# One more table moved from gathers to the one-hot matmul lookup, for the last batch tile only, with its product in a rotating work bank

A Trainium2 kernel in raw Bass, reviewed for correctness before it was run.

## The reference

~~~python
import numpy as np
import jax
import jax.numpy as jnp
def _softmax(x, axis=-1):
    return jax.nn.softmax(x, axis=axis)
def _gelu(x):
    return jax.nn.gelu(x, approximate=True)
def _silu(x):
    return jax.nn.silu(x)
def _sigmoid(x):
    return jax.nn.sigmoid(x)
def _layernorm(x, axis=-1, eps=1e-05):
    m = jnp.mean(x, axis=axis, keepdims=True)
    v = jnp.var(x, axis=axis, keepdims=True)
    return (x - m) / jnp.sqrt(v + eps)
def _scatter_add(tgt, idx, src, axis=0):
    return tgt.at[idx].add(src)
def _segment_sum(src, seg, n):
    return jax.ops.segment_sum(src, seg, n)
kernel_name = 'mk_dlrm_tower_d1_rec_r8_993cc0'
def setup_inputs(seed: int=0):
    np.random.seed(seed)
    _w = jnp.asarray
    def _rec_inputs():
        import jax
        import jax.numpy as jnp
        _tk = jax.random.key(seed)
        ids = jnp.stack([jax.random.randint(jax.random.fold_in(_tk, 200 + f), (512,), 0, v, jnp.int32) for f, v in enumerate([1000, 1250, 125000, 1250, 1250, 1000, 12500, 1250, 12500, 12500, 12500, 1000, 1250, 1250, 1250, 12500, 1000, 1000, 1250, 1000, 1000, 1000, 1250, 12500, 12500, 1000])], axis=1)
        tbl_0 = 0.05 * jax.random.normal(jax.random.fold_in(_tk, 500 + 0), (1000, 128), jnp.float32)
        tbl_1 = 0.05 * jax.random.normal(jax.random.fold_in(_tk, 500 + 1), (1250, 128), jnp.float32)
        tbl_2 = 0.05 * jax.random.normal(jax.random.fold_in(_tk, 500 + 2), (125000, 128), jnp.float32)
        tbl_3 = 0.05 * jax.random.normal(jax.random.fold_in(_tk, 500 + 3), (1250, 128), jnp.float32)
        tbl_4 = 0.05 * jax.random.normal(jax.random.fold_in(_tk, 500 + 4), (1250, 128), jnp.float32)
        tbl_5 = 0.05 * jax.random.normal(jax.random.fold_in(_tk, 500 + 5), (1000, 128), jnp.float32)
        tbl_6 = 0.05 * jax.random.normal(jax.random.fold_in(_tk, 500 + 6), (12500, 128), jnp.float32)
        tbl_7 = 0.05 * jax.random.normal(jax.random.fold_in(_tk, 500 + 7), (1250, 128), jnp.float32)
        tbl_8 = 0.05 * jax.random.normal(jax.random.fold_in(_tk, 500 + 8), (12500, 128), jnp.float32)
        tbl_9 = 0.05 * jax.random.normal(jax.random.fold_in(_tk, 500 + 9), (12500, 128), jnp.float32)
        tbl_10 = 0.05 * jax.random.normal(jax.random.fold_in(_tk, 500 + 10), (12500, 128), jnp.float32)
        tbl_11 = 0.05 * jax.random.normal(jax.random.fold_in(_tk, 500 + 11), (1000, 128), jnp.float32)
        tbl_12 = 0.05 * jax.random.normal(jax.random.fold_in(_tk, 500 + 12), (1250, 128), jnp.float32)
        tbl_13 = 0.05 * jax.random.normal(jax.random.fold_in(_tk, 500 + 13), (1250, 128), jnp.float32)
        tbl_14 = 0.05 * jax.random.normal(jax.random.fold_in(_tk, 500 + 14), (1250, 128), jnp.float32)
        tbl_15 = 0.05 * jax.random.normal(jax.random.fold_in(_tk, 500 + 15), (12500, 128), jnp.float32)
        tbl_16 = 0.05 * jax.random.normal(jax.random.fold_in(_tk, 500 + 16), (1000, 128), jnp.float32)
        tbl_17 = 0.05 * jax.random.normal(jax.random.fold_in(_tk, 500 + 17), (1000, 128), jnp.float32)
        tbl_18 = 0.05 * jax.random.normal(jax.random.fold_in(_tk, 500 + 18), (1250, 128), jnp.float32)
        tbl_19 = 0.05 * jax.random.normal(jax.random.fold_in(_tk, 500 + 19), (1000, 128), jnp.float32)
        tbl_20 = 0.05 * jax.random.normal(jax.random.fold_in(_tk, 500 + 20), (1000, 128), jnp.float32)
        tbl_21 = 0.05 * jax.random.normal(jax.random.fold_in(_tk, 500 + 21), (1000, 128), jnp.float32)
        tbl_22 = 0.05 * jax.random.normal(jax.random.fold_in(_tk, 500 + 22), (1250, 128), jnp.float32)
        tbl_23 = 0.05 * jax.random.normal(jax.random.fold_in(_tk, 500 + 23), (12500, 128), jnp.float32)
        tbl_24 = 0.05 * jax.random.normal(jax.random.fold_in(_tk, 500 + 24), (12500, 128), jnp.float32)
        tbl_25 = 0.05 * jax.random.normal(jax.random.fold_in(_tk, 500 + 25), (1000, 128), jnp.float32)
        _rk = jax.random.fold_in(_tk, 7)
        r_dense_features = -0.000520686 + 1.00062 * jax.random.normal(jax.random.fold_in(_rk, 101), (512, 128), jnp.float32)
        W_top1 = 0.0405887 * jax.random.normal(jax.random.fold_in(_tk, 801), (607, 512), jnp.float32)
        W_top2 = 0.0441942 * jax.random.normal(jax.random.fold_in(_tk, 802), (512, 256), jnp.float32)
        W_top3 = 0.0625 * jax.random.normal(jax.random.fold_in(_tk, 803), (256, 1), jnp.float32)
        b_top1 = jnp.zeros((512,), jnp.float32)
        b_top2 = jnp.zeros((256,), jnp.float32)
        return (r_dense_features, ids, tbl_0, tbl_1, tbl_2, tbl_3, tbl_4, tbl_5, tbl_6, tbl_7, tbl_8, tbl_9, tbl_10, tbl_11, tbl_12, tbl_13, tbl_14, tbl_15, tbl_16, tbl_17, tbl_18, tbl_19, tbl_20, tbl_21, tbl_22, tbl_23, tbl_24, tbl_25, W_top1, b_top1, W_top2, b_top2, W_top3)
    r_dense_features, ids, tbl_0, tbl_1, tbl_2, tbl_3, tbl_4, tbl_5, tbl_6, tbl_7, tbl_8, tbl_9, tbl_10, tbl_11, tbl_12, tbl_13, tbl_14, tbl_15, tbl_16, tbl_17, tbl_18, tbl_19, tbl_20, tbl_21, tbl_22, tbl_23, tbl_24, tbl_25, W_top1, b_top1, W_top2, b_top2, W_top3 = _rec_inputs()
    def _L0_rec_setup():
        import jax, jax.numpy as jnp
        import numpy as np
        F = 26
        N = F + 1
        _TRIU_I, _TRIU_J = np.triu_indices(N, k=1)
        key = jax.random.key(seed)
        k1, k2 = jax.random.split(key)
        B, D = (2048, 128)
        dense_features = jax.random.normal(k1, (B, D), dtype=jnp.float32)
        sparse_features = jax.random.normal(k2, (B, F, D), dtype=jnp.float32)
        return {'dense_features': dense_features, 'sparse_features': sparse_features}
    _L0_rec_all = _L0_rec_setup()
    _L0_rec_in = {k: v for k, v in _L0_rec_all.items() if k in ()}
    del _L0_rec_all
    return {'r_dense_features': r_dense_features, 'ids': ids, 'tbl_0': tbl_0, 'tbl_1': tbl_1, 'tbl_2': tbl_2, 'tbl_3': tbl_3, 'tbl_4': tbl_4, 'tbl_5': tbl_5, 'tbl_6': tbl_6, 'tbl_7': tbl_7, 'tbl_8': tbl_8, 'tbl_9': tbl_9, 'tbl_10': tbl_10, 'tbl_11': tbl_11, 'tbl_12': tbl_12, 'tbl_13': tbl_13, 'tbl_14': tbl_14, 'tbl_15': tbl_15, 'tbl_16': tbl_16, 'tbl_17': tbl_17, 'tbl_18': tbl_18, 'tbl_19': tbl_19, 'tbl_20': tbl_20, 'tbl_21': tbl_21, 'tbl_22': tbl_22, 'tbl_23': tbl_23, 'tbl_24': tbl_24, 'tbl_25': tbl_25, 'W_top1': W_top1, 'b_top1': b_top1, 'W_top2': W_top2, 'b_top2': b_top2, 'W_top3': W_top3}
def reference(r_dense_features, ids, tbl_0, tbl_1, tbl_2, tbl_3, tbl_4, tbl_5, tbl_6, tbl_7, tbl_8, tbl_9, tbl_10, tbl_11, tbl_12, tbl_13, tbl_14, tbl_15, tbl_16, tbl_17, tbl_18, tbl_19, tbl_20, tbl_21, tbl_22, tbl_23, tbl_24, tbl_25, W_top1, b_top1, W_top2, b_top2, W_top3):
    import jax
    import jax.numpy as jnp
    def _L0_rec_ref(dense_features, sparse_features):
        import jax, jax.numpy as jnp
        import numpy as np
        F = 26
        N = F + 1
        _TRIU_I, _TRIU_J = np.triu_indices(N, k=1)
        combined = jnp.concatenate([dense_features[:, None, :], sparse_features], axis=1)
        interactions = jnp.einsum('bnd,bmd->bnm', combined, combined)
        interactions_flat = interactions[:, _TRIU_I, _TRIU_J]
        return jnp.concatenate([dense_features, interactions_flat], axis=1)
    e = jnp.stack([tbl_0[ids[:, 0]], tbl_1[ids[:, 1]], tbl_2[ids[:, 2]], tbl_3[ids[:, 3]], tbl_4[ids[:, 4]], tbl_5[ids[:, 5]], tbl_6[ids[:, 6]], tbl_7[ids[:, 7]], tbl_8[ids[:, 8]], tbl_9[ids[:, 9]], tbl_10[ids[:, 10]], tbl_11[ids[:, 11]], tbl_12[ids[:, 12]], tbl_13[ids[:, 13]], tbl_14[ids[:, 14]], tbl_15[ids[:, 15]], tbl_16[ids[:, 16]], tbl_17[ids[:, 17]], tbl_18[ids[:, 18]], tbl_19[ids[:, 19]], tbl_20[ids[:, 20]], tbl_21[ids[:, 21]], tbl_22[ids[:, 22]], tbl_23[ids[:, 23]], tbl_24[ids[:, 24]], tbl_25[ids[:, 25]]], axis=1)
    z = _L0_rec_ref(r_dense_features, e)
    z = z.reshape(z.shape[0], -1)
    h = jnp.concatenate([z, r_dense_features], axis=1)
    h = jnp.maximum(h @ W_top1 + b_top1, 0.0)
    h = jnp.maximum(h @ W_top2 + b_top2, 0.0)
    y = h @ W_top3
    return y
_drawn_inputs = setup_inputs
def setup_inputs(seed=0):
    import zlib
    import numpy as np
    out = dict(_drawn_inputs(seed))
    spreads = {'b_top1': (0.0, 0.1), 'b_top2': (0.0, 0.1)}
    factors = {}
    for name, (base, spread) in spreads.items():
        noise = np.random.default_rng([zlib.crc32(name.encode()), seed]).standard_normal(out[name].shape)
        drawn = base * np.exp(spread * noise) if base else spread * noise
        out[name] = jnp.asarray(drawn.astype(out[name].dtype))
    for name, factor in factors.items():
        out[name] = (out[name] * factor).astype(out[name].dtype)
    return out
~~~

## The kernel before

This version passed the check below.

~~~python
from contextlib import ExitStack
import concourse.bass as bass
from concourse import mybir
F32 = mybir.dt.float32
F32R = mybir.dt.float32r
I32 = mybir.dt.int32
ALU = mybir.AluOpType
ACT = mybir.ActivationFunctionType
P = 128
LOOKUP = [0, 16, 17, 19, 20, 21, 25]
ACT_CHUNKS = 1
BANK = 512
SLOTS = 32
PACK = P // SLOTS
NCH = 3
WARM = 10
def chunk_blocks(n_features):
    blocks, at = [], 0
    for c in range(0, n_features - 1, NCH):
        blocks.append((c, c + 1, at, n_features - 1 - c))
        at += n_features - 1 - c
    return blocks, at
def gather_groups(n_tables):
    groups = []
    for f in range(n_tables):
        if f in LOOKUP:
            continue
        if groups and groups[-1][-1] == f - 1 and len(groups[-1]) < BANK // P:
            groups[-1].append(f)
        else:
            groups.append([f])
    return sorted(groups, key=lambda g: -len(g))
def steps(tiles, groups, lookups, gram_banks, spread_banks):
    order = []
    for o in range(lookups):
        order.append(("lookup", 0, o))
        if o == 0:
            order.append(("inputs", 0, 0))
        if 2 <= o < groups + 2:
            order.append(("group", 0, o - 2))
    order += [("group", 0, g) for g in range(lookups - 2, groups)]
    for t in range(tiles):
        last = t == tiles - 1
        more = [("group", t + 1, g) for g in range(groups)] if not last else []
        if t == 0:
            order += [more.pop(0)]
        elif not last:
            order += [("layer2", t - 1, m) for m in range(2)]
        order += [("gram", t, q) for q in range(gram_banks // 2)]
        if t and not last:
            order.append(("layer3", t - 1, 0))
        order += [("gram", t, q) for q in range(gram_banks // 2, gram_banks)]
        if not last:
            order.append(("dense", t, 0))
        order += [("spread", t, b) for b in range(spread_banks)]
        order += more[:1]
        order += [("pairs", t, h) for h in range(2)]
        order += more[1:3]
        more = more[3:]
        order += [("layer1", t, h) for h in range(2)]
        if t + 1 < tiles - 1:
            order += more
        elif not last:
            order += more[:-2]
            order += [("layer2", t, m) for m in range(2)] + [more[-2]]
            order += [("layer3", t, 0), ("dense", t + 1, 0), more[-1]]
    order += [("layer2", tiles - 1, m) for m in range(2)] + [("layer3", tiles - 1, 0)]
    return order
def build(nc, dense, ids, lookup_ids, tables, W1, W1_pairs, b1, W2, b2, W3, out):
    B, D = dense.shape
    NF = len(tables)
    N = NF + 1
    TILES = B // P
    PACKS = P // PACK
    PAIRS = N * (N - 1) // 2
    BLOCKS, CH = chunk_blocks(N)
    H1, H2 = W1.shape[1], W2.shape[1]
    K1, K2 = H1 // P, H2 // P
    GROUPS = gather_groups(NF)
    NG = len(GROUPS)
    GATHERED = [f for g in GROUPS for f in g]
    COL = {f: i for i, f in enumerate(GATHERED)}
    NL = len(LOOKUP)
    ROWS = tables[LOOKUP[0]].shape[0]
    RCH = -(-ROWS // P)
    VCH = RCH - ACT_CHUNKS
    RP = ROWS // RCH
    WORK = 4
    RING = 3
    CBANK = BANK // P
    GR = P - SLOTS + N - 1
    GB = PACKS // CBANK
    BANKS_OF_BLOCKS = [[0, 7], [1, 6], [2, 5, 8], [3, 4]]
    STEPS = steps(TILES, NG, NL, GB, len(BANKS_OF_BLOCKS))
    COPIED_BY = {"gram": ["VA"] * GB, "spread": ["V", "A"] * 2, "pairs": ["V", "A"], "layer2": ["V", "A"],
                 "layer3": ["A"]}
    work = [(what, t, i) for what, t, i in STEPS if what in COPIED_BY]
    NC = K1 + K2 + K2
    assert N % NCH == 0 and CH <= P and K1 == 4 and RP * RCH == ROWS and PACKS == SLOTS and K2 == 2
    with ExitStack() as ctx:
        def sb(name, shape, dt):
            return ctx.enter_context(nc.sbuf_tensor(name, shape, dt))
        def banks(name, n):
            return [ctx.enter_context(nc.psum_tensor(f"{name}{i}", [P, BANK], F32)) for i in range(n)]
        def sem(name):
            return ctx.enter_context(nc.semaphore(name))
        ident = sb("ident", [P, P], F32)
        idx = sb("idx", [P, TILES, NF], I32)
        emb = sb("emb", [P, 2, len(GATHERED), D], F32)
        dense_sb = sb("dense_sb", [P, TILES, D], F32)
        xt = sb("xt", [P, B, SLOTS], F32)
        dense_t = sb("dense_t", [P, B], F32)
        minus_row_i = sb("minus_row_i", [P, RCH], I32)
        minus_row = sb("minus_row", [P, RCH], F32)
        apart = sb("apart", [RP, B], F32)
        want = sb("want", [RP, RING, B], I32)
        table = sb("table", [RP, RING, RCH * D], F32)
        part = [sb(f"part{k}", [RP, RING, RCH * D], F32R) for k in range(2)]
        hot = sb("hot", [RP, RING, RCH, B], F32R)
        gram = sb("gram", [P, N, PACKS], F32)
        z = sb("z", [NCH * PACKS, PACK, CH], F32)
        zt = sb("zt", [CH, NCH, P], F32)
        w1a = sb("w1a", [P, H1], F32)
        w1z = sb("w1z", [CH, NCH, H1], F32)
        w1d = sb("w1d", [P, H1], F32)
        w2 = sb("w2", [P, K1, H2], F32)
        small = sb("small", [NC, P], F32)
        cols = sb("cols", [P, NC], F32)
        h1 = sb("h1", [P, K1, P], F32)
        h2 = sb("h2", [P, K2, P], F32)
        y = sb("y", [1, B], F32)
        tr_ps = banks("tr_ps", 2)
        work_ps = banks("work_ps", WORK)
        mm_ps = banks("mm_ps", 2)
        b1_col, b2_col, w3_col = cols[:, 0:K1], cols[:, K1:K1 + K2], cols[:, K1 + K2:NC]
        s_idx = sem("s_idx")
        s_dense = sem("s_dense")
        s_small = sem("s_small")
        s_w1 = sem("s_w1")
        s_w1z = sem("s_w1z")
        s_w2 = sem("s_w2")
        s_out = sem("s_out")
        s_want = [sem(f"s_want{o}") for o in range(NL)]
        s_table = [sem(f"s_table{o}") for o in range(NL)]
        s_emb = [[sem(f"s_emb{t}_{g}") for g in range(NG)] for t in range(TILES)]
        s_zero = sem("s_zero")
        s_ident = sem("s_ident")
        s_iota = sem("s_iota")
        s_pad = sem("s_pad")
        s_minus_row = sem("s_minus_row")
        s_part0 = sem("s_part0")
        s_part1 = sem("s_part1")
        s_hot = sem("s_hot")
        s_hot_act = sem("s_hot_act")
        s_apart = sem("s_apart")
        s_w1sum = sem("s_w1sum")
        s_zero_col = sem("s_zero_col")
        s_look = sem("s_look")
        s_lcopy = sem("s_lcopy")
        s_tr = sem("s_tr")
        s_tra = sem("s_tra")
        s_work = sem("s_work")
        s_wv = sem("s_wv")
        s_wa = sem("s_wa")
        s_l1 = sem("s_l1")
        s_h1v = sem("s_h1v")
        s_h1a = sem("s_h1a")
        FIRST = 2
        def tr_use(t, g):
            return FIRST + t * NG + g
        def use(what, t, i):
            return work.index((what, t, i))
        def work_bank(what, t, i):
            return work_ps[use(what, t, i) % WORK]
        def copies(engine, u):
            return sum(engine in COPIED_BY[what][i] for what, _, i in work[:u + 1])
        def layer1_ps(m):
            return mm_ps[m // (K1 // 2)][:, m % (K1 // 2) * P:(m % (K1 // 2) + 1) * P]
        def gram_to_sb(copy, t, q, j):
            quad = slice(j * SLOTS, min((j + 1) * SLOTS, GR))
            src = work_bank("gram", t, q)[quad, :].rearrange("p (i n) -> p i n", i=CBANK)
            return copy(gram[quad, 0:N - 1, q * CBANK:(q + 1) * CBANK].rearrange("p c i -> p i c"),
                        src[:, :, j * (N - 1):(j + 1) * (N - 1)])
        def columns_to_z(copy, t, b):
            for i, block in enumerate(BANKS_OF_BLOCKS[b]):
                _, r, at, n = BLOCKS[block]
                src = work_bank("spread", t, b)[0:NCH * PACKS, i * P:(i + 1) * P].rearrange("p (j r) -> p j r", j=PACK)
                last = copy(z[:, :, at:at + n], src[:, :, r - 1:r - 1 + n])
            return last
        def pairs_to_zt(copy, t, h):
            n = PACK // 2
            src = work_bank("pairs", t, h)[0:CH, 0:n * NCH * PACKS]
            return copy(zt[:].rearrange("p k (q j) -> p j k q", j=PACK)[:, h * n:(h + 1) * n],
                        src.rearrange("p (j k q) -> p j k q", j=n, k=NCH))
        block = ctx.enter_context(nc.Block())
        @block.sync
        def _(sp):
            sp.dma_start(idx[:], ids.rearrange("(t p) f -> p t f", p=P)).then_inc(s_idx, 16)
            full = RP // 16 * 16
            def load_table(o):
                if o >= RING:
                    sp.wait_ge(s_part1, o - RING + 1)
                    sp.wait_ge(s_hot_act, (o - RING + 1) * ACT_CHUNKS)
                sp.dma_start(want[:, o % RING, :], lookup_ids[o].partition_broadcast(RP)).then_inc(s_want[o], 16)
                rows = tables[LOOKUP[o]].rearrange("(p c) d -> p (c d)", c=RCH)
                sp.dma_start(table[0:full, o % RING, :], rows[0:full]).then_inc(s_table[o], 16)
                sp.dma_start(table[full:RP, o % RING, :], rows[full:RP]).then_inc(s_table[o], 16)
            load_table(0)
            sp.dma_start(dense_sb[:], dense.rearrange("(t p) d -> p t d", p=P)).then_inc(s_dense, 16)
            sp.dma_start(small[0:K1, :], b1.rearrange("(k p) -> k p", p=P)).then_inc(s_small, 16)
            sp.dma_start(small[K1:K1 + K2, :], b2.rearrange("(k p) -> k p", p=P)).then_inc(s_small, 16)
            sp.dma_start(small[K1 + K2:NC, :], W3.rearrange("(k p) o -> k (p o)", p=P)).then_inc(s_small, 16)
            for o in range(1, NL):
                load_table(o)
            sp.dma_start(w1a[:], W1[0:D, :]).then_inc(s_w1, 16)
            sp.dma_start(w1d[:], W1[D + PAIRS:2 * D + PAIRS, :]).then_inc(s_w1, 16)
            sp.dma_start(w1z[:], W1_pairs.rearrange("k p n -> p k n")).then_inc(s_w1z, 16)
            sp.dma_start(w2[:], W2.rearrange("(k p) n -> p k n", p=P)).then_inc(s_w2, 16)
            sp.wait_ge(s_wa, copies("A", len(work) - 1))
            sp.dma_start(out.rearrange("b o -> o b"), y[:]).then_inc(s_out, 16)
            sp.wait_ge(s_out, 16)
        @block.gpsimd
        def _(pool):
            nc.gpsimd.memset(ident[:], 0.0).then_inc(s_zero, 1)
            nc.gpsimd.iota(minus_row_i[:], pattern=[[-1, RCH]], base=0, channel_multiplier=-RCH).then_inc(s_iota, 1)
            pool.wait_ge(s_zero, 1)
            nc.gpsimd.affine_select(out=ident[:], in_=ident[:], compare_op=ALU.not_equal, fill=1.0, base=0,
                                    pattern=[[-1, P]], channel_multiplier=1).then_inc(s_ident, 1)
            pool.wait_ge(s_idx, 16)
            for t in range(TILES):
                for g, group in enumerate(GROUPS):
                    if t >= 2:
                        pool.wait_ge(s_tr, tr_use(t - 2, g) + 1)
                    for f in group:
                        nc.gpsimd.indirect_dma_start(
                            out=emb[:, t % 2, COL[f], :], out_offset=None, in_=tables[f],
                            in_offset=bass.IndirectOffsetOnAxis(ap=idx[:, t, f:f + 1], axis=0),
                        ).then_inc(s_emb[t][g], 16)
        @block.tensor
        def _(pe):
            def warm():
                pe.wait_ge(s_ident, 1)
                for _ in range(WARM):
                    nc.tensor.matmul(work_ps[0][:, 0:P], ident[:], ident[:], start=True, stop=True)
            def inputs():
                pe.wait_ge(s_dense, 16)
                for t in range(TILES):
                    last = nc.tensor.transpose(tr_ps[0][:, t * P:(t + 1) * P], dense_sb[:, t, :], ident[:])
                last.then_inc(s_tr, 1)
                pe.wait_ge(s_small, 48)
                nc.tensor.transpose(tr_ps[1][:, 0:NC], small[:], ident[0:NC, 0:NC]).then_inc(s_tr, 1)
            def lookup(o):
                if o >= 2:
                    pe.wait_ge(s_lcopy, o - 1)
                for k, made in enumerate((s_part0, s_part1)):
                    pe.wait_ge(made, o + 1)
                    for c in range(RCH):
                        if k == 0 and c < VCH:
                            pe.wait_ge(s_hot, o * VCH + c + 1)
                        elif k == 0:
                            pe.wait_ge(s_hot_act, o * ACT_CHUNKS + c - VCH + 1)
                        last = nc.tensor.matmul(mm_ps[o % 2][:, 0:B], part[k][:, o % RING, c * D:(c + 1) * D],
                                                hot[:, o % RING, c, :], start=(c == 0 and k == 0),
                                                stop=(c == RCH - 1 and k == 1))
                last.then_inc(s_look, 1)
            def group(t, g):
                u = tr_use(t, g)
                pe.wait_ge(s_emb[t][g], 16 * len(GROUPS[g]))
                pe.wait_ge(s_tra, u - 1)
                for i, f in enumerate(GROUPS[g]):
                    last = nc.tensor.transpose(tr_ps[u % 2][:, i * P:(i + 1) * P], emb[:, t % 2, COL[f], :],
                                               ident[:])
                last.then_inc(s_tr, 1)
            def bank_free(u):
                if u >= WORK:
                    pe.wait_ge(s_wv, copies("V", u - WORK))
                    pe.wait_ge(s_wa, copies("A", u - WORK))
            def gram_bank(t, q):
                if q == 0:
                    pe.wait_ge(s_tra, tr_use(t, NG - 1) + 1)
                    pe.wait_ge(s_lcopy, NL)
                    pe.wait_ge(s_pad, 1)
                bank_free(use("gram", t, q))
                for i in range(CBANK):
                    s = t * P + (q * CBANK + i) * PACK
                    dst = work_bank("gram", t, q)[0:GR, i * P:i * P + PACK * (N - 1)]
                    last = nc.tensor.matmul(
                        dst.rearrange("p (s n) -> p s n", s=PACK),
                        xt[:].rearrange("p s n -> p (s n)")[:, s * SLOTS + 1:s * SLOTS + 1 + GR], xt[:, s:s + PACK, 0:N - 1],
                        start=True, stop=True)
                last.then_inc(s_work, 1)
            def spread(t, b):
                u = use("gram", t, GB - 1)
                pe.wait_ge(s_wv, copies("V", u))
                pe.wait_ge(s_wa, copies("A", u))
                pe.wait_ge(s_zero_col, 1)
                bank_free(use("spread", t, b))
                for i, block in enumerate(BANKS_OF_BLOCKS[b]):
                    c = BLOCKS[block][0]
                    last = nc.tensor.transpose(work_bank("spread", t, b)[0:NCH * PACKS, i * P:i * P + GR],
                                               gram[0:GR, c:c + NCH, :].rearrange("p c q -> p (c q)"),
                                               ident[0:GR, 0:GR])
                last.then_inc(s_work, 1)
            def pairs(t, h):
                u = use("spread", t, len(BANKS_OF_BLOCKS) - 1)
                pe.wait_ge(s_wv, copies("V", u))
                pe.wait_ge(s_wa, copies("A", u))
                bank_free(use("pairs", t, h))
                for i in range(PACK // 2):
                    at = i * NCH * PACKS
                    last = nc.tensor.transpose(work_bank("pairs", t, h)[0:CH, at:at + NCH * PACKS],
                                               z[:, h * PACK // 2 + i, :], ident[0:NCH * PACKS, 0:NCH * PACKS])
                last.then_inc(s_work, 1)
            def layer1_dense(t):
                if t == 0:
                    pe.wait_ge(s_w1sum, 1)
                    pe.wait_ge(s_lcopy, NL)
                else:
                    pe.wait_ge(s_h1v, 2 * t)
                    pe.wait_ge(s_h1a, 2 * t)
                for m in range(K1):
                    nc.tensor.matmul(layer1_ps(m), w1a[:, m * P:(m + 1) * P], dense_t[:, t * P:(t + 1) * P],
                                     start=(m % (K1 // 2) == 0), stop=False, skip_group_check=True)
            def layer1_pairs(t, h):
                if t == 0:
                    pe.wait_ge(s_w1z, 16)
                u = use("pairs", t, 1)
                pe.wait_ge(s_wv, copies("V", u))
                pe.wait_ge(s_wa, copies("A", u))
                for m in range(h * K1 // 2, (h + 1) * K1 // 2):
                    for k in range(NCH):
                        last = nc.tensor.matmul(layer1_ps(m), w1z[:, k, m * P:(m + 1) * P], zt[:, k, :],
                                                start=False, stop=(k == NCH - 1), skip_group_check=True)
                last.then_inc(s_l1, 1)
            def layer2(t):
                if t == 0:
                    pe.wait_ge(s_w2, 16)
                for m in range(K2):
                    bank_free(use("layer2", t, m))
                for k in range(K1):
                    pe.wait_ge(s_h1v if k < K1 // 2 else s_h1a, 2 * t + k % (K1 // 2) + 1)
                    for m in range(K2):
                        last = nc.tensor.matmul(work_bank("layer2", t, m)[:, 0:P], w2[:, k, m * P:(m + 1) * P],
                                                h1[:, k, :], start=(k == 0), stop=(k == K1 - 1))
                        if k == K1 - 1:
                            last.then_inc(s_work, 1)
            def layer3(t):
                u = use("layer2", t, K2 - 1)
                pe.wait_ge(s_wv, copies("V", u))
                pe.wait_ge(s_wa, copies("A", u))
                bank_free(use("layer3", t, 0))
                for k in range(K2):
                    last = nc.tensor.matmul(work_bank("layer3", t, 0)[0:1, 0:P], w3_col[:, k:k + 1], h2[:, k, :],
                                            start=(k == 0), stop=(k == K2 - 1))
                last.then_inc(s_work, 1)
            warm()
            for what, t, i in STEPS:
                if what == "lookup":
                    lookup(i)
                elif what == "inputs":
                    inputs()
                elif what == "group":
                    group(t, i)
                elif what == "gram":
                    gram_bank(t, i)
                elif what == "dense":
                    layer1_dense(t)
                elif what == "spread":
                    spread(t, i)
                elif what == "pairs":
                    pairs(t, i)
                elif what == "layer1":
                    layer1_pairs(t, i)
                elif what == "layer2" and i == 0:
                    layer2(t)
                elif what == "layer3":
                    layer3(t)
        @block.vector
        def _(dve):
            def rows():
                dve.wait_ge(s_iota, 1)
                nc.vector.tensor_copy(minus_row[:], minus_row_i[:]).then_inc(s_minus_row, 1)
                dve.wait_ge(s_minus_row, 1)
            def one_hot(o):
                dve.wait_ge(s_want[o], 16)
                for c in range(VCH):
                    nc.vector.tensor_scalar(hot[:, o % RING, c, :], want[:, o % RING, :],
                                            minus_row[0:RP, c:c + 1], 0.0, ALU.add,
                                            ALU.is_equal).then_inc(s_hot, 1)
            def build(o):
                if o >= RING:
                    dve.wait_ge(s_look, o - RING + 1)
                one_hot(o)
                dve.wait_ge(s_part0, o + 1)
                nc.vector.tensor_tensor(part[1][:, o % RING, :], table[:, o % RING, :],
                                        part[0][:, o % RING, :].bitcast(F32), ALU.subtract).then_inc(s_part1, 1)
            def gram_copy(t, q):
                dve.wait_ge(s_work, use("gram", t, q) + 1)
                for j in range(PACK // 2):
                    last = gram_to_sb(nc.vector.tensor_copy, t, q, j)
                last.then_inc(s_wv, 1)
            def spread_copy(t, b):
                dve.wait_ge(s_work, use("spread", t, b) + 1)
                columns_to_z(nc.vector.tensor_copy, t, b).then_inc(s_wv, 1)
            def pairs_copy(t):
                dve.wait_ge(s_work, use("pairs", t, 0) + 1)
                pairs_to_zt(nc.vector.tensor_copy, t, 0).then_inc(s_wv, 1)
            def w1_sum():
                dve.wait_ge(s_w1, 32)
                nc.vector.tensor_tensor(w1a[:], w1a[:], w1d[:], ALU.add).then_inc(s_w1sum, 1)
            def relu(out_, in_, bias):
                return nc.vector.tensor_scalar(out_, in_, bias, 0.0, ALU.add, ALU.max)
            def layer1_relu(t):
                if t == 0:
                    dve.wait_ge(s_tra, FIRST)
                dve.wait_ge(s_l1, 2 * t + 1)
                for m in range(K1 // 2):
                    relu(h1[:, m, :], layer1_ps(m), b1_col[:, m:m + 1]).then_inc(s_h1v, 1)
            def layer2_relu(t):
                dve.wait_ge(s_work, use("layer2", t, 0) + 1)
                relu(h2[:, 0, :], work_bank("layer2", t, 0)[:, 0:P], b2_col[:, 0:1]).then_inc(s_wv, 1)
            rows()
            nc.vector.memset(xt[:, :, N:SLOTS], 0.0).then_inc(s_pad, 1)
            build(0)
            build(1)
            nc.vector.memset(gram[:, N - 1, :], 0.0).then_inc(s_zero_col, 1)
            for what, t, i in STEPS:
                if what == "lookup" and i + 2 < NL:
                    build(i + 2)
                elif what == "lookup" and i == NL - 1:
                    w1_sum()
                elif what == "gram":
                    gram_copy(t, i)
                elif what == "spread" and i % 2 == 0:
                    spread_copy(t, i)
                elif what == "pairs" and i == 0:
                    pairs_copy(t)
                elif what == "layer1" and i == 0:
                    layer1_relu(t)
                elif what == "layer2" and i == 0:
                    layer2_relu(t)
        @block.scalar
        def _(act):
            def build(o):
                act.wait_ge(s_table[o], 32)
                if o >= RING:
                    act.wait_ge(s_look, o - RING + 1)
                nc.scalar.copy(part[0][:, o % RING, :], table[:, o % RING, :]).then_inc(s_part0, 1)
                act.wait_ge(s_want[o], 16)
                if o == 0:
                    act.wait_ge(s_minus_row, 1)
                for c in range(VCH, RCH):
                    done = o * ACT_CHUNKS + c - VCH
                    if done:
                        act.wait_ge(s_hot_act, done)
                    nc.scalar.activation(apart[:], want[:, o % RING, :], ACT.Abs,
                                         bias=minus_row[0:RP, c:c + 1]).then_inc(s_apart, 1)
                    act.wait_ge(s_apart, done + 1)
                    nc.scalar.activation(hot[:, o % RING, c, :], apart[:], ACT.Relu, bias=1.0,
                                         scale=-1.0).then_inc(s_hot_act, 1)
            def lookup_copy(o):
                act.wait_ge(s_look, o + 1)
                nc.scalar.copy(xt[:, :, LOOKUP[o] + 1], mm_ps[o % 2][:, 0:B]).then_inc(s_lcopy, 1)
            def inputs_copy():
                act.wait_ge(s_tr, 1)
                nc.scalar.copy(xt[:, :, 0], tr_ps[0][:, 0:B])
                nc.scalar.copy(dense_t[:], tr_ps[0][:, 0:B]).then_inc(s_tra, 1)
                act.wait_ge(s_tr, 2)
                nc.scalar.copy(cols[:], tr_ps[1][:, 0:NC]).then_inc(s_tra, 1)
                act.wait_ge(s_tra, 2)
            def group_copy(t, g):
                u = tr_use(t, g)
                n, f = len(GROUPS[g]), GROUPS[g][0] + 1
                act.wait_ge(s_tr, u + 1)
                nc.scalar.copy(xt[:, t * P:(t + 1) * P, f:f + n].rearrange("p s f -> p f s"),
                               tr_ps[u % 2][:, 0:n * P].rearrange("p (f s) -> p f s", f=n)).then_inc(s_tra, 1)
            def gram_copy(t, q):
                act.wait_ge(s_work, use("gram", t, q) + 1)
                for j in range(PACK // 2, PACK):
                    last = gram_to_sb(nc.scalar.copy, t, q, j)
                last.then_inc(s_wa, 1)
            def spread_copy(t, b):
                act.wait_ge(s_work, use("spread", t, b) + 1)
                columns_to_z(nc.scalar.copy, t, b).then_inc(s_wa, 1)
            def pairs_copy(t):
                act.wait_ge(s_work, use("pairs", t, 1) + 1)
                pairs_to_zt(nc.scalar.copy, t, 1).then_inc(s_wa, 1)
            def relu(out_, in_, bias):
                return nc.scalar.activation(out_, in_, ACT.Relu, bias=bias)
            def layer1_relu(t):
                act.wait_ge(s_l1, 2 * t + 2)
                for m in range(K1 // 2, K1):
                    relu(h1[:, m, :], layer1_ps(m), b1_col[:, m:m + 1]).then_inc(s_h1a, 1)
            def layer2_relu(t):
                act.wait_ge(s_work, use("layer2", t, 1) + 1)
                relu(h2[:, 1, :], work_bank("layer2", t, 1)[:, 0:P], b2_col[:, 1:2]).then_inc(s_wa, 1)
            def result(t):
                act.wait_ge(s_work, use("layer3", t, 0) + 1)
                nc.scalar.copy(y[0:1, t * P:(t + 1) * P], work_bank("layer3", t, 0)[0:1, 0:P]).then_inc(s_wa, 1)
            build(0)
            build(1)
            for what, t, i in STEPS:
                if what == "lookup":
                    if i + 2 < NL:
                        build(i + 2)
                    lookup_copy(i)
                elif what == "inputs":
                    inputs_copy()
                elif what == "group":
                    group_copy(t, i)
                elif what == "gram":
                    gram_copy(t, i)
                elif what == "spread" and i % 2 == 1:
                    spread_copy(t, i)
                elif what == "pairs" and i == 1:
                    pairs_copy(t)
                elif what == "layer1" and i == 1:
                    layer1_relu(t)
                elif what == "layer2" and i == 1:
                    layer2_relu(t)
                elif what == "layer3":
                    result(t)
N_TABLES = 26
def kernel(**inputs):
    import numpy as np
    import concourse.bacc as bacc
    from concourse.bass_utils import run_bass_kernel_spmd
    nc = bacc.Bacc("TRN2", target_bir_lowering=False, num_devices=1)
    names = ["r_dense_features", "ids"] + [f"tbl_{f}" for f in range(N_TABLES)]
    names += ["W_top1", "b_top1", "W_top2", "b_top2", "W_top3"]
    arrays = {name: np.ascontiguousarray(inputs[name]) for name in names}
    arrays["lookup_ids"] = np.ascontiguousarray(arrays["ids"][:, LOOKUP].T)
    W1, D, N = arrays["W_top1"], arrays["r_dense_features"].shape[1], N_TABLES + 1
    blocks, rows = chunk_blocks(N)
    W1_pairs = np.zeros((NCH, rows, W1.shape[1]), W1.dtype)
    for q in range(NCH):
        for c0, r0, at, n in blocks:
            c = c0 + q
            first = D + c * N - c * (c + 1) // 2
            W1_pairs[q, at + c + 1 - r0:at + n] = W1[first:first + N - 1 - c]
    arrays["W1_pairs"] = W1_pairs
    aps = {name: nc.dram_tensor(f"in_{name}", a.shape, mybir.dt.from_np(a.dtype), kind="ExternalInput").ap()
           for name, a in arrays.items()}
    out = nc.dram_tensor("out", (arrays["ids"].shape[0], 1), F32, kind="ExternalOutput").ap()
    build(nc, aps["r_dense_features"], aps["ids"], aps["lookup_ids"],
          [aps[f"tbl_{f}"] for f in range(N_TABLES)],
          aps["W_top1"], aps["W1_pairs"], aps["b_top1"], aps["W_top2"], aps["b_top2"], aps["W_top3"], out)
    r = run_bass_kernel_spmd(nc, [{f"in_{name}": a for name, a in arrays.items()}], core_ids=[0])
    return r.results[0]["out"]
~~~

## The change

The kernel replaces row gathers with one-hot matmuls for seven 1000-row tables; this change does the same for table 5, but only for the last 128 samples. One indirect gather is thereby removed from the GpSimd queue in the last tile. The operands are built by a new `build` step in the middle of tile 0's gram work, in the existing three-slot ring. The product is computed later in tile 0, in one of the four rotating work banks, and ScalarE copies it into `xt` well before the last tile's gram matmuls.

~~~diff
--- before.py
+++ after.py
@@ -7,8 +7,9 @@
 ALU = mybir.AluOpType
 ACT = mybir.ActivationFunctionType
 P = 128
 LOOKUP = [0, 16, 17, 19, 20, 21, 25]
+LAST = 5
 ACT_CHUNKS = 1
 BANK = 512
 SLOTS = 32
 PACK = P // SLOTS
@@ -46,15 +47,19 @@
             order += [more.pop(0)]
         elif not last:
             order += [("layer2", t - 1, m) for m in range(2)]
         order += [("gram", t, q) for q in range(gram_banks // 2)]
+        if t == 0:
+            order.append(("build", tiles - 1, 0))
         if t and not last:
             order.append(("layer3", t - 1, 0))
         order += [("gram", t, q) for q in range(gram_banks // 2, gram_banks)]
         if not last:
             order.append(("dense", t, 0))
         order += [("spread", t, b) for b in range(spread_banks)]
         order += more[:1]
+        if t == 0:
+            order.append(("last_lookup", tiles - 1, 0))
         order += [("pairs", t, h) for h in range(2)]
         order += more[1:3]
         more = more[3:]
         order += [("layer1", t, h) for h in range(2)]
@@ -80,8 +85,10 @@
     NG = len(GROUPS)
     GATHERED = [f for g in GROUPS for f in g]
     COL = {f: i for i, f in enumerate(GATHERED)}
     NL = len(LOOKUP)
+    WHOLE = LOOKUP + [LAST]
+    ALL = len(WHOLE)
     ROWS = tables[LOOKUP[0]].shape[0]
     RCH = -(-ROWS // P)
     VCH = RCH - ACT_CHUNKS
     RP = ROWS // RCH
@@ -92,9 +99,9 @@
     GB = PACKS // CBANK
     BANKS_OF_BLOCKS = [[0, 7], [1, 6], [2, 5, 8], [3, 4]]
     STEPS = steps(TILES, NG, NL, GB, len(BANKS_OF_BLOCKS))
     COPIED_BY = {"gram": ["VA"] * GB, "spread": ["V", "A"] * 2, "pairs": ["V", "A"], "layer2": ["V", "A"],
-                 "layer3": ["A"]}
+                 "layer3": ["A"], "last_lookup": ["A"]}
     work = [(what, t, i) for what, t, i in STEPS if what in COPIED_BY]
     NC = K1 + K2 + K2
     assert N % NCH == 0 and CH <= P and K1 == 4 and RP * RCH == ROWS and PACKS == SLOTS and K2 == 2
     with ExitStack() as ctx:
@@ -139,10 +146,10 @@
         s_w1 = sem("s_w1")
         s_w1z = sem("s_w1z")
         s_w2 = sem("s_w2")
         s_out = sem("s_out")
-        s_want = [sem(f"s_want{o}") for o in range(NL)]
-        s_table = [sem(f"s_table{o}") for o in range(NL)]
+        s_want = [sem(f"s_want{o}") for o in range(ALL)]
+        s_table = [sem(f"s_table{o}") for o in range(ALL)]
         s_emb = [[sem(f"s_emb{t}_{g}") for g in range(NG)] for t in range(TILES)]
         s_zero = sem("s_zero")
         s_ident = sem("s_ident")
         s_iota = sem("s_iota")
@@ -164,8 +171,12 @@
         s_wa = sem("s_wa")
         s_l1 = sem("s_l1")
         s_h1v = sem("s_h1v")
         s_h1a = sem("s_h1a")
+        def gathered(t, g):
+            return [f for f in GROUPS[g] if t < TILES - 1 or f != LAST]
+        def samples(o):
+            return slice((TILES - 1) * P if WHOLE[o] == LAST else 0, B)
         FIRST = 2
         def tr_use(t, g):
             return FIRST + t * NG + g
         def use(what, t, i):
@@ -201,17 +212,17 @@
                 if o >= RING:
                     sp.wait_ge(s_part1, o - RING + 1)
                     sp.wait_ge(s_hot_act, (o - RING + 1) * ACT_CHUNKS)
                 sp.dma_start(want[:, o % RING, :], lookup_ids[o].partition_broadcast(RP)).then_inc(s_want[o], 16)
-                rows = tables[LOOKUP[o]].rearrange("(p c) d -> p (c d)", c=RCH)
+                rows = tables[WHOLE[o]].rearrange("(p c) d -> p (c d)", c=RCH)
                 sp.dma_start(table[0:full, o % RING, :], rows[0:full]).then_inc(s_table[o], 16)
                 sp.dma_start(table[full:RP, o % RING, :], rows[full:RP]).then_inc(s_table[o], 16)
             load_table(0)
             sp.dma_start(dense_sb[:], dense.rearrange("(t p) d -> p t d", p=P)).then_inc(s_dense, 16)
             sp.dma_start(small[0:K1, :], b1.rearrange("(k p) -> k p", p=P)).then_inc(s_small, 16)
             sp.dma_start(small[K1:K1 + K2, :], b2.rearrange("(k p) -> k p", p=P)).then_inc(s_small, 16)
             sp.dma_start(small[K1 + K2:NC, :], W3.rearrange("(k p) o -> k (p o)", p=P)).then_inc(s_small, 16)
-            for o in range(1, NL):
+            for o in range(1, ALL):
                 load_table(o)
             sp.dma_start(w1a[:], W1[0:D, :]).then_inc(s_w1, 16)
             sp.dma_start(w1d[:], W1[D + PAIRS:2 * D + PAIRS, :]).then_inc(s_w1, 16)
             sp.dma_start(w1z[:], W1_pairs.rearrange("k p n -> p k n")).then_inc(s_w1z, 16)
@@ -227,12 +238,12 @@
             nc.gpsimd.affine_select(out=ident[:], in_=ident[:], compare_op=ALU.not_equal, fill=1.0, base=0,
                                     pattern=[[-1, P]], channel_multiplier=1).then_inc(s_ident, 1)
             pool.wait_ge(s_idx, 16)
             for t in range(TILES):
-                for g, group in enumerate(GROUPS):
+                for g in range(NG):
                     if t >= 2:
                         pool.wait_ge(s_tr, tr_use(t - 2, g) + 1)
-                    for f in group:
+                    for f in gathered(t, g):
                         nc.gpsimd.indirect_dma_start(
                             out=emb[:, t % 2, COL[f], :], out_offset=None, in_=tables[f],
                             in_offset=bass.IndirectOffsetOnAxis(ap=idx[:, t, f:f + 1], axis=0),
                         ).then_inc(s_emb[t][g], 16)
@@ -248,27 +259,32 @@
                     last = nc.tensor.transpose(tr_ps[0][:, t * P:(t + 1) * P], dense_sb[:, t, :], ident[:])
                 last.then_inc(s_tr, 1)
                 pe.wait_ge(s_small, 48)
                 nc.tensor.transpose(tr_ps[1][:, 0:NC], small[:], ident[0:NC, 0:NC]).then_inc(s_tr, 1)
-            def lookup(o):
-                if o >= 2:
-                    pe.wait_ge(s_lcopy, o - 1)
+            def products(o, dst):
                 for k, made in enumerate((s_part0, s_part1)):
                     pe.wait_ge(made, o + 1)
                     for c in range(RCH):
                         if k == 0 and c < VCH:
                             pe.wait_ge(s_hot, o * VCH + c + 1)
                         elif k == 0:
                             pe.wait_ge(s_hot_act, o * ACT_CHUNKS + c - VCH + 1)
-                        last = nc.tensor.matmul(mm_ps[o % 2][:, 0:B], part[k][:, o % RING, c * D:(c + 1) * D],
-                                                hot[:, o % RING, c, :], start=(c == 0 and k == 0),
+                        last = nc.tensor.matmul(dst, part[k][:, o % RING, c * D:(c + 1) * D],
+                                                hot[:, o % RING, c, samples(o)], start=(c == 0 and k == 0),
                                                 stop=(c == RCH - 1 and k == 1))
-                last.then_inc(s_look, 1)
+                return last
+            def lookup(o):
+                if o >= 2:
+                    pe.wait_ge(s_lcopy, o - 1)
+                products(o, mm_ps[o % 2][:, 0:B]).then_inc(s_look, 1)
+            def last_lookup(t):
+                bank_free(use("last_lookup", t, 0))
+                products(ALL - 1, work_bank("last_lookup", t, 0)[:, 0:P]).then_inc(s_work, 1)
             def group(t, g):
                 u = tr_use(t, g)
-                pe.wait_ge(s_emb[t][g], 16 * len(GROUPS[g]))
+                pe.wait_ge(s_emb[t][g], 16 * len(gathered(t, g)))
                 pe.wait_ge(s_tra, u - 1)
-                for i, f in enumerate(GROUPS[g]):
+                for i, f in enumerate(gathered(t, g)):
                     last = nc.tensor.transpose(tr_ps[u % 2][:, i * P:(i + 1) * P], emb[:, t % 2, COL[f], :],
                                                ident[:])
                 last.then_inc(s_tr, 1)
             def bank_free(u):
@@ -279,8 +295,10 @@
                 if q == 0:
                     pe.wait_ge(s_tra, tr_use(t, NG - 1) + 1)
                     pe.wait_ge(s_lcopy, NL)
                     pe.wait_ge(s_pad, 1)
+                    if t == TILES - 1:
+                        pe.wait_ge(s_wa, copies("A", use("last_lookup", t, 0)))
                 bank_free(use("gram", t, q))
                 for i in range(CBANK):
                     s = t * P + (q * CBANK + i) * PACK
                     dst = work_bank("gram", t, q)[0:GR, i * P:i * P + PACK * (N - 1)]
@@ -356,8 +374,10 @@
             warm()
             for what, t, i in STEPS:
                 if what == "lookup":
                     lookup(i)
+                elif what == "last_lookup":
+                    last_lookup(t)
                 elif what == "inputs":
                     inputs()
                 elif what == "group":
                     group(t, i)
@@ -383,9 +403,9 @@
                 dve.wait_ge(s_minus_row, 1)
             def one_hot(o):
                 dve.wait_ge(s_want[o], 16)
                 for c in range(VCH):
-                    nc.vector.tensor_scalar(hot[:, o % RING, c, :], want[:, o % RING, :],
+                    nc.vector.tensor_scalar(hot[:, o % RING, c, samples(o)], want[:, o % RING, samples(o)],
                                             minus_row[0:RP, c:c + 1], 0.0, ALU.add,
                                             ALU.is_equal).then_inc(s_hot, 1)
             def build(o):
                 if o >= RING:
@@ -428,8 +448,10 @@
                 if what == "lookup" and i + 2 < NL:
                     build(i + 2)
                 elif what == "lookup" and i == NL - 1:
                     w1_sum()
+                elif what == "build":
+                    build(ALL - 1)
                 elif what == "gram":
                     gram_copy(t, i)
                 elif what == "spread" and i % 2 == 0:
                     spread_copy(t, i)
@@ -452,16 +474,20 @@
                 for c in range(VCH, RCH):
                     done = o * ACT_CHUNKS + c - VCH
                     if done:
                         act.wait_ge(s_hot_act, done)
-                    nc.scalar.activation(apart[:], want[:, o % RING, :], ACT.Abs,
+                    nc.scalar.activation(apart[:, samples(o)], want[:, o % RING, samples(o)], ACT.Abs,
                                          bias=minus_row[0:RP, c:c + 1]).then_inc(s_apart, 1)
                     act.wait_ge(s_apart, done + 1)
-                    nc.scalar.activation(hot[:, o % RING, c, :], apart[:], ACT.Relu, bias=1.0,
+                    nc.scalar.activation(hot[:, o % RING, c, samples(o)], apart[:, samples(o)], ACT.Relu, bias=1.0,
                                          scale=-1.0).then_inc(s_hot_act, 1)
             def lookup_copy(o):
                 act.wait_ge(s_look, o + 1)
                 nc.scalar.copy(xt[:, :, LOOKUP[o] + 1], mm_ps[o % 2][:, 0:B]).then_inc(s_lcopy, 1)
+            def last_lookup_copy(t):
+                act.wait_ge(s_work, use("last_lookup", t, 0) + 1)
+                nc.scalar.copy(xt[:, t * P:(t + 1) * P, LAST + 1],
+                               work_bank("last_lookup", t, 0)[:, 0:P]).then_inc(s_wa, 1)
             def inputs_copy():
                 act.wait_ge(s_tr, 1)
                 nc.scalar.copy(xt[:, :, 0], tr_ps[0][:, 0:B])
                 nc.scalar.copy(dense_t[:], tr_ps[0][:, 0:B]).then_inc(s_tra, 1)
@@ -469,9 +495,9 @@
                 nc.scalar.copy(cols[:], tr_ps[1][:, 0:NC]).then_inc(s_tra, 1)
                 act.wait_ge(s_tra, 2)
             def group_copy(t, g):
                 u = tr_use(t, g)
-                n, f = len(GROUPS[g]), GROUPS[g][0] + 1
+                n, f = len(gathered(t, g)), gathered(t, g)[0] + 1
                 act.wait_ge(s_tr, u + 1)
                 nc.scalar.copy(xt[:, t * P:(t + 1) * P, f:f + n].rearrange("p s f -> p f s"),
                                tr_ps[u % 2][:, 0:n * P].rearrange("p (f s) -> p f s", f=n)).then_inc(s_tra, 1)
             def gram_copy(t, q):
@@ -503,8 +529,12 @@
                 if what == "lookup":
                     if i + 2 < NL:
                         build(i + 2)
                     lookup_copy(i)
+                elif what == "build":
+                    build(ALL - 1)
+                elif what == "last_lookup":
+                    last_lookup_copy(t)
                 elif what == "inputs":
                     inputs_copy()
                 elif what == "group":
                     group_copy(t, i)
@@ -528,9 +558,9 @@
     nc = bacc.Bacc("TRN2", target_bir_lowering=False, num_devices=1)
     names = ["r_dense_features", "ids"] + [f"tbl_{f}" for f in range(N_TABLES)]
     names += ["W_top1", "b_top1", "W_top2", "b_top2", "W_top3"]
     arrays = {name: np.ascontiguousarray(inputs[name]) for name in names}
-    arrays["lookup_ids"] = np.ascontiguousarray(arrays["ids"][:, LOOKUP].T)
+    arrays["lookup_ids"] = np.ascontiguousarray(arrays["ids"][:, LOOKUP + [LAST]].T)
     W1, D, N = arrays["W_top1"], arrays["r_dense_features"].shape[1], N_TABLES + 1
     blocks, rows = chunk_blocks(N)
     W1_pairs = np.zeros((NCH, rows, W1.shape[1]), W1.dtype)
     for q in range(NCH):
~~~

## The check

The check is the build for the chip, then a run in the instruction-level simulator with its race detector on. The run must end, and the outputs must be finite and agree with the reference within bounds. The ways it can end:

A. it passes
B. a data race: two accesses to the same memory (SBUF, PSUM or DRAM) that nothing orders, a PSUM bank conflict among them
C. a semaphore race: a wait that different increments can meet, or an increment or clear that is not ordered with a wait and can change what the wait sees
D. deadlock or hang: instructions wait on each other for ever, whether the build finds the cycle, the simulator stops, or the run times out
E. NaN or inf turns up in an output or on the way
F. wrong values: finite, but they differ from the reference by more than the check allows
G. a read of memory that was never written or still holds another tile's data, or an access out of bounds
H. the build refuses the kernel: no space, an operand or instruction that the hardware rules do not allow, or a check of the builder such as low-precision accumulation
I. the chip stops the program with an error

## The review, before the run

Constants: TILES=4, NG=6, NL=7, ALL=8, RCH=8, VCH=7, RP=125, RING=3, WORK=4. `GROUPS` is [1–4], [5–8], [9–12], [13–15], [22–24], [18].

**Ring reuse (least trust).** The new lookup is o=7, ring slot 1, last used by o=4.
- `load_table(7)` waits for `s_part1` ≥ 5 and `s_hot_act` ≥ 5. These cover the DVE reads of `want` and `table` for o=4 and the ScalarE reads of both.
- Both `build(7)` bodies wait for `s_look` ≥ 5, so lookup 4's matmuls have finished with `hot` and `part`. Lookup 4 itself waited for `s_part1` ≥ 5, so DVE's read of `part[0]` is also ahead of ScalarE's overwrite.
- `apart`: `done`=7, so ScalarE waits for `s_hot_act` ≥ 7 before writing and `s_apart` ≥ 8 before reading.

**Counts in `products(7)`.** `s_hot` is 49 after seven lookups; PE waits for 50 to 56, and DVE adds seven. `s_hot_act`, `s_part0` and `s_part1` are each awaited at 8, and each reaches 8. `s_look` stays at 7 because this product increments `s_work`. `s_want` and `s_table` now have ALL entries.

**Work banks.** Tile 0 grams are u=0–7, spreads 8–11, `last_lookup` 12, pairs 13–14, layer2 15–16.
- u=12 takes bank 0. `bank_free(12)` waits for V=9 and A=8, which includes the copy of spread u=8 from that bank.
- The next user of bank 0 is u=16. It waits for A ≥ `copies("A", 12)` = 8+2+1 = 11, which includes `last_lookup_copy`.
- Every `s_work` wait derives from `use`, and PE, DVE and ScalarE all walk the same `STEPS`, so the shift by one is uniform. `"build"` is not in `COPIED_BY` and uses no bank.
- Pairs wait for the spread copies, layer1 for V=11 and A=12; these match the copies issued.
- The accumulation has one start and one stop, alone in its bank.

**`xt`.** `last_lookup_copy` writes slot 6, samples 384–511. `gram_bank(3, 0)` adds a wait for `s_wa` ≥ 11. The gram of an earlier tile reads at most 122 elements from slot 1 of a four-sample pack, so it never reaches tile 3.

**Shortened gather.** `gathered(3, 1)` is [6, 7, 8]. Pool adds 48 and PE waits for 48; three transposes fill columns 0–383, and ScalarE copies n=3 to slots 7–9. Feature 5 was first in its group, so the run stays contiguous. The `emb` column left unwritten for tile 3 is not read. `s_tr` and `s_tra` still count one per group.

**Deadlock.**
- The W1 loads now queue behind `load_table(7)`, which needs DVE and ScalarE `build(4)`. Those occur at lookup step 2, before `w1_sum` at step 6.
- DVE `build(7)` waits for ScalarE `build(7)`, which follows gram copy 3 on ScalarE. PE grams 0–3 need no free bank.
- PE reaches `last_lookup` after both builds have been placed earlier in their engines' streams.

**Shapes and values.** Table 5 has 1000 rows, so the (p c) split holds. `lookup_ids` row 7 is `ids[:, 5]`, agreeing with `WHOLE[7]`. Writes and reads of `hot` both use columns 384:512. The float32r matmul has the same dtypes and 125-row contraction as before, with 128 moving columns. The two-part split keeps the same accuracy as the other lookups. No SBUF or PSUM allocation grows, and there are 69 kernel semaphores against the 256 on the core, of which some are reserved.

**Scoping.** `last_lookup` calls `bank_free`, defined later in the same function, but only after that definition has run. The PE chain ignores `"build"` and the DVE chain ignores `"last_lookup"`, as intended.

Chances: A 93%, B 2%, C 1%, D 1%, E 0.5%, F 1%, G 0.5%, H 1%, I 0%.
Forecast: A

## The result

The version passed the check.

## Which parts matter

Each of these was run through the same check:

- the change without its part at lines 252 to 360 (from `def lookup(o):`) of the kernel before: deadlocked ("DeadlockException: Deadlock detected! / simulate(): machine quiescent with 53 timeline(s) still parked — deadlock: /   core 0 I-1343: parked on SemWait { wait: SyncWait { sync_type: semaphore, id: 166, ant_name: Some("s_l1"), wait_mode: sem_ge_imm, wait_value: Some(1), wait_reg: None }, receive_overhead_ns: 7 }")
- the change without its part at lines 464 to 532 (from `def inputs_copy():`) of the kernel before: was refused by the build ("IndexError: index 7 for dimension 0 is out of range [0, 7) for [7, 512]. Note bass does not support negative indexing. /   line 567, in kernel: build(nc, aps["r_dense_features"], aps["ids"], aps["lookup_ids"], /   line 207, in build: @block.sync")

## Why

The version passed, so both runs below show what a missing part does. They do not point to a defect in the finished change.

**One count shared by all engines.** `"last_lookup"` is in `COPIED_BY`, so it takes place 12 in `work`, after eight grams and four spreads. Pairs become 13 and 14. Every wait on `s_work`, `s_wv` and `s_wa` derives from that list, so PE must issue the product and ScalarE must copy it.

The run without the part from `def lookup(o):` shows this. In code order:
- PE's tile 0 stream runs spreads, pairs, then `layer1_pairs(0, 0)`, which increments `s_l1`.
- ScalarE's stream runs `last_lookup_copy`, then `pairs_copy`.
- DVE's stream runs `pairs_copy`, then `layer1_relu(0)`.

Without the PE product, `s_work` stops at 14: 12 plus two pairs. By count, `last_lookup_copy`, which waits for 13, is let through by the first pairs increment. ScalarE's `pairs_copy` then waits for 15, which never comes.

PE waits at `pe.wait_ge(s_wa, copies("A", u))` for 12 and has 11, so it never raises `s_l1`. DVE is left at `dve.wait_ge(s_l1, 2 * t + 1)` with value 1. That value fits the printed wait on `s_l1`, since ScalarE waits on `s_l1` for `2 * t + 2`. The tool line names only this wait; the rest of the chain is read from the code.

That run also restored the full gather wait in `group`. For tile 3, group 1, PE would then want 64 where Pool gives 48. The stop in tile 0 came first, so this second break did not show.

**The index array.** `load_table` runs over `range(1, ALL)` and reads `lookup_ids[o]`. The host therefore needs `LOOKUP + [LAST]`. The second run kept seven rows, and the build stopped at index 7 in `@block.sync`. It stopped before saying anything about the ScalarE lines left out with it.

**The ring.** Lookup 7 uses slot 1, last used by lookup 4.
- `load_table(7)` waits for `s_part1` and `s_hot_act` at 5.
- Both builds wait for `s_look` at 5.
- A wait for 4 in `load_table(7)` would let lookup 4's `want` and `table` be overwritten while its builds could still read them (not run). The builds' wait on `s_look` is, by reading, already met: ScalarE has passed `lookup_copy(6)`, which waits for 7, and DVE has copied tile 0 grams, which PE issues after `s_lcopy` reaches 7.

**The product's bank.** Use 12 falls on work bank 0. `bank_free(12)` waits for V=9 and A=8, which covers the copy of spread 8. The next user, 16, waits for A=11, which covers `last_lookup_copy`.

Keeping `mm_ps[o % 2]` would have been wrong. The `("dense", 0, 0)` step has already begun the layer 1 sums in both `mm_ps` banks with `stop=False`, and the product would overwrite one of them (not run). The Trainium skill's page "PSUM — Partial Sum Buffer" adds that a starting matmul clears the written-bits of its whole bank in the quadrants it writes.

**`xt` slot 6.** `last_lookup_copy` alone writes it for samples 384 to 511. `gram_bank(3, 0)` adds a wait for `s_wa` at 11. PE has already waited for 12 in `layer1_pairs(0, 0)`, so by reading, the added line states the dependency but is not needed for the order (not run).

**The shortened group.** `gathered(3, 1)` is [6, 7, 8], and Pool, PE and ScalarE all use it. ScalarE copies three features to slots 7 to 9. With the old `n` and `f`, they would land in slots 6 to 8 and stale columns in slot 9 (not run).

**Not settled.** No run isolates the ring waits, the `samples(o)` slices, the `group_copy` line or the added `gram_bank` wait.

## On a chip

The check judged correctness in the simulator, so whether one gather fewer repays a further whole-table load, a half-megabyte by the shapes in the code, is open. Nothing shown says how closely the simulator's float32r rounding matches the chip.

## The review in hindsight

The forecast was right. The deciding step was the recount of `work` with the new entry at 12: "Every `s_work` wait derives from `use`, and PE, DVE and ScalarE all walk the same `STEPS`, so the shift by one is uniform." Together with "layer1 for V=11 and A=12", this is the count that the run without the PE part breaks: A stays at 11 and PE never raises `s_l1`.

The line "`lookup_ids` row 7 is `ids[:, 5]`, agreeing with `WHOLE[7]`" is the other point a run bears out, since seven rows were refused at the build.

The review lists the new wait in `gram_bank(3, 0)` as the guard for `xt`. It does not note that PE's own wait for A=12 in tile 0 already gives that order. This does not affect the verdict. The ring was named as least trusted; no run tests it apart from the pass of the whole.

## What to carry to other kernels

When a step is added to a list from which semaphore values are computed, check that every engine carries out its share: one engine that skips it leaves later waits one short, as in the run that deadlocked. The wait a tool prints may sit well downstream, so walk back from it to the first count that falls short. When a loop bound grows, check every array it indexes, host-prepared inputs included.
